# A change to a kernel

A Trainium2 kernel in raw Bass for eight cores. Each change is traced through the code before it is run; then its result is given, and at the end why.

## The inputs

From the reference program:

~~~python
kernel_name = 'mk_seq_preln_d2_jaxref_1024_8afe0c'
~~~

The reference program's inputs, by name, type and shape, before any split over the cores:

~~~text
L0_attn_x: float32 [8, 2048, 1024]
L0_attn_W_DQ: float32 [512, 64]
L0_attn_W_UQ: float32 [64, 512]
L0_attn_W_DKV: float32 [1024, 64]
L0_attn_W_UKV: float32 [128, 1024]
L0_attn_W_QR: float32 [64, 64]
L0_attn_W_KR: float32 [64, 64]
L0_attn_W_O: float32 [64, 64]
L0_attn_q_norm_w: float32 [64]
L0_attn_k_norm_w: float32 [64]
L0_ffn_weight: float32 [1024, 1024]
L1_attn_W_dq: float32 [256, 1024]
L1_attn_W_uq: float32 [1024, 256]
L1_attn_W_dkv: float32 [256, 1024]
L1_attn_W_uk: float32 [1024, 256]
L1_attn_W_uv: float32 [1024, 256]
L1_attn_W_o: float32 [1024, 1024]
L1_ffn_W1: float32 [1024, 4096]
L1_ffn_b1: float32 [4096]
L1_ffn_quantum_phases: float32 [4096]
L1_ffn_quantum_weights_real: float32 [4096]
L1_ffn_quantum_weights_imag: float32 [4096]
L1_ffn_W2: float32 [4096, 1024]
L1_ffn_b2: float32 [1024]
~~~

## The kernel

This version passes the check below. Parts that the changes do not touch are left out, as marked.

~~~python
import itertools
import math
import numpy as np
import concourse.bass as bass
import concourse.mybir as mybir
from concourse.bass_utils import run_bass_kernel_spmd
F32 = mybir.dt.float32
BF16 = mybir.dt.bfloat16
AF = mybir.ActivationFunctionType
OP = mybir.AluOpType
AX = mybir.AxisListType
T = 2048
D = 1024
NCH = 8
NQ = 4
QW = 512
# ... lines 17 to 29 left out
LO, HI = slice(0, 64), slice(64, 128)
# ... lines 31 to 34 left out
    def up(self, *step):
        self.n += 1
        assert (self.name, *step) not in self.counted
        self.counted[(self.name, *step)] = self.n
        return self.sem, 1
# ... lines 40 to 43 left out
    def at(self, *step):
        return self.sem, self.known[(self.name, *step)] if self.known else 1
def pair_steps():
    out = []
    for c in range(NCH):
        for qq in range(NQ):
# ... lines 50 to 52 left out
STEP = pair_steps()
NSTEP = len(STEP)
FIRST = {s[5]: n for n, s in enumerate(STEP) if s[2] == 0}
LAST = {s[5]: n for n, s in enumerate(STEP) if s[2] == 4 * s[1] + 3}
E_TURN = list(itertools.accumulate((1 if s[2] else 0 for s in STEP), initial=0))
E_USER = {E_TURN[n]: n for n, s in enumerate(STEP) if s[2]}
# ... lines 59 to 66 stand in the diff
        return None
    return (w - 2 + (t - 4) // 3, (t - 4) % 3) if qq == 2 else (w - 2 if qq == 1 else w - 1, t - 4)
class Kernel:
    def __init__(self, known):
        self.nc = bass.Bass("TRN2", target_bir_lowering=False, dynamic_dma_scratch_size=1024)
        self.counted = {}
        self.known = known
        self.declare_dram()
        self.allocate()
    def sig(self, name):
        return Sig(self.nc, name, self.counted, self.known)
    def declare_dram(self):
        self.dr = {}
        for name, shape, dt in (
# ... lines 81 to 87 left out
            self.dr[name] = self.nc.dram_tensor(name, shape, dt, kind="ExternalInput").ap()
        self.y_out = self.nc.dram_tensor("y_out", [T, D], F32, kind="ExternalOutput").ap()
# ... lines 90 to 93 left out
    def allocate(self):
        K = 1024
        self.XA = self.sb("XA", [128, NCH, T])
        self.X = [self.XA[:, c, :] for c in range(NCH)]
# ... lines 98 to 102 left out
        self.ALL1 = self.sb("ALL1", [128, 128])
        self.SM = self.sb("SM", [128, 64])
# ... lines 105 to 113 left out
        self.PSA = self.nc.alloc_psum_tensor("PS", [128, 8 * QW], F32)
        self.PS = [self.PSA[:, QW * i:QW * (i + 1)] for i in range(8)]
# ... lines 116 to 127 left out
        self.EQT, self.EKT, self.WOE2, self.BO, self.G2 = (
            self.ov(nm, [128, 128], F32, 90 * K + 512 * i) for i, nm in enumerate(("EQT", "EKT", "WOE2", "BO", "G2")))
# ... lines 130 to 141 left out
        self.SQ0, self.LNT0, self.RS0 = (
            (first[:], self.SCR[:, 1024 * i:1024 * (i + 1)]) for i, first in enumerate((self.SQ, self.LNT, self.RS)))
# ... lines 144 to 171 left out
        self.QK, self.VP = (qk0, qk1), (vp0, vp1)
        self.ZA, self.REC, self.TMP, self.LNZ = (za0, za1), (rec0, rec1), (tmp0, tmp1), (lnz0, self.TMPE)
# ... lines 174 to 203 left out
    def pe_entry(self, e):
# ... lines 205 to 208 left out
        self.pe_l0a_ov(e)
        self.pe_spread0(e, 0)
        self.pe_x(e, 2)
        self.pe_spread0(e, 1)
# ... lines 213 to 224 stand in the diff
    def pe_x(self, e, g):
        for c in range(NCH):
            n = 8 * g + c
            if n >= 4:
# ... lines 229 to 236 left out
    def pe_spread0(self, e, g):
        e.wait_ge(*self.pool.at("ones"))
        e.wait_ge(*self.dve.at("dge", g))
        if g:
            e.wait_ge(*self.act.at("rb", 0, g - 1))
        for k in range(2):
            mm = e.matmul(self.PS[4 + k][:], self.ALL1[:], self.DGE[g % 2][:, QW * k:QW * (k + 1)], start=True, stop=True)
        mm.then_inc(*self.pe.up("stats", g))
    def act_entry(self, e):
        e.wait_ge(*self.pool.at("ones"))
        e.activation(self.SM[:, 6:7], self.SM[:, 5:6], AF.Ln)
        self.act_x(e, 0)
        self.act_x(e, 1)
        self.act_stats(e, 0)
        self.act_x(e, 2)
        self.act_stats(e, 1)
        self.act_unit(e, 0, 0, 0)
# ... lines 254 to 264 stand in the diff
            n = 8 * g + c
            if n % 4 != 3:
                e.wait_ge(*self.pe.at("xT", n))
                e.activation(self.X[c][:, QW * g:QW * (g + 1)], self.PS[n % 4][:], AF.Copy).then_inc(*self.act.up("x", n))
# ... lines 269 to 271 left out
        e.activation(rs, self.MV[:, 8 * g + 1:8 * (g + 1):2], AF.Ln, bias=self.SM[:, 5:6]).then_inc(*self.act.up("rsd_ln", g))
        e.wait_ge(*self.act.at("rsd_ln", g))
        e.activation(rs, rs, AF.Exp, scale=-0.5).then_inc(*self.act.up("rsd", g))
    def act_stats(self, e, g):
        cols = slice(QW * g, QW * (g + 1))
        e.wait_ge(*self.pe.at("stats", g))
        e.activation(self.MU[:, cols], self.PS[4][:], AF.Copy)
        e.activation(self.RBC[:, cols], self.PS[5][:], AF.Copy).then_inc(*self.act.up("rb", 0, g))
    def dve_entry(self, e):
        for g in range(NQ):
# ... lines 282 to 292 left out
            for n in (8 * g + 3, 8 * g + 7):
                e.wait_ge(*self.pe.at("xT", n))
                e.tensor_copy(self.X[n % 8][:, QW * g:QW * (g + 1)], self.PS[3][:]).then_inc(*self.dve.up("x", n))
            if g == 1:
                self.dve_l0a_ov(e)
# ... lines 298 to 305 stand in the diff
        e.wait_ge(*self.dve.at("mv", g))
        e.wait_ge(*self.act.at("rsd", g))
        for i in range(4):
            tt = 4 * g + i
# ... lines 310 to 320 stand in the diff
        L, cols = ln // 2, slice(QW * qq, QW * (qq + 1))
        m, q = self.ln_banks(ln, qq)
        e.wait_ge(*self.pool.at("squares", L, 28 + qq))
        if qq >= 2:
# ... lines 325 to 329 left out
        for qq in which:
            self.act_ln_mean(e, ln, qq)
        for qq in which:
            self.act_ln_rstd(e, ln, qq)
    def pe_ln(self, e, qq):
        cols = slice(QW * qq, QW * (qq + 1))
# ... lines 336 to 341 left out
        for c in range(NCH):
            e.wait_ge(*self.pool.at("ff0", qq, c))
            e.matmul(self.PS[m][:], self.MEAN1[:], self.X[c][:, cols], start=(c == 0), stop=(c == 7))
# ... lines 345 to 349 left out
    def act_ln_squares(self, e, qq):
        for c in range(NCH):
            if c >= 2:
                e.wait_ge(*self.pe.at("ln_q", qq, c - 2))
            elif qq:
                e.wait_ge(*(self.pe.at("ln", 2, qq - 1) if c else self.pe.at("ln_q", qq - 1, 6)))
            e.wait_ge(*self.pool.at("ff0", qq, c))
            e.activation((self.RBF, self.TMPE)[c % 2], self.X[c][:, QW * qq:QW * (qq + 1)], AF.Square).then_inc(*self.act.up("ln_sq", qq, c))
    def act_ln_mean(self, e, ln, qq):
        cols = slice(QW * qq, QW * (qq + 1))
        m = self.ln_banks(ln, qq)[0]
        e.wait_ge(*self.pe.at("ln", ln, qq))
        e.activation(self.MU[:, cols], self.PS[m][:], AF.Copy).then_inc(*self.act.up("mu", ln, qq))
        e.activation(self.SA[:, cols], self.PS[m][:], AF.Square).then_inc(*self.act.up("ln_mu2", ln, qq))
    def act_ln_rstd(self, e, ln, qq):
        cols = slice(QW * qq, QW * (qq + 1))
        e.wait_ge(*self.dve.at("ln_var", ln, qq))
        e.activation(self.SA[:, cols], self.SA[:, cols], AF.Ln).then_inc(*self.act.up("ln_ln", ln, qq))
# ... lines 368 to 371 left out
    def dve_lnv(self, e, ln, qq):
        cols = slice(QW * qq, QW * (qq + 1))
        e.wait_ge(*self.act.at("ln_mu2", ln, qq))
        e.scalar_tensor_tensor(self.SA[:, cols], self.PS[self.ln_banks(ln, qq)[1]][:], LN_EPS, self.SA[:, cols],
                               OP.add, OP.subtract).then_inc(*self.dve.up("ln_var", ln, qq))
# ... lines 377 to 399 stand in the diff
        if u:
# ... lines 401 to 412 stand in the diff
                    e.wait_ge(*s)
    def pe_unit(self, e, L, c, u):
        self.pe_banks_free(e, L, c, u)
        if L:
            self.pe_unit1(e, c, u)
        else:
            self.pe_unit0(e, c, u)
    def pe_bsum(self, e, L, c):
# ... lines 421 to 426 stand in the diff
        if L:
            for u in range(N_UNIT[L]):
                self.pe_unit(e, L, 0, u)
        self.pe_bsum(e, L, 0)
        for n in range(0, NSTEP + 6, 2):
            for i in (n, n + 1):
                if i < NSTEP:
                    self.pe_scores(e, L, i)
            for i in (n - 2, n - 1):
                if 0 <= i < NSTEP:
                    self.pe_values(e, L, i)
            if n == NSTEP + 2:
# ... lines 439 to 442 left out
            if 4 <= n < NSTEP + 4 and n - 3 == LAST[STEP[n - 3][5]]:
                self.pe_zsum(e, L, STEP[n - 3][5])
            c, g = n // 40 + 1, n % 40 // 2
            if c < NCH:
                if UNIT_AT[L][g] is not None:
                    self.pe_unit(e, L, c, UNIT_AT[L][g])
                if g == BOUND_AT[L]:
                    self.pe_bsum(e, L, c)
        for qq in range(2, NQ):
            self.pe_lnf(e, 2 * L + 1, qq)
    def e_tile(self, L, n):
        return self.EB[E_TURN[n] % 4] if STEP[n][2] else self.ZA[L][STEP[n][5] % 2]
    def pe_scores(self, e, L, n):
        c, qq, t, kc, q0, w = STEP[n]
        qk, s = self.QK[L][c % 2], n % 2
        if n >= 2:
            e.wait_ge(*self.act.at("exp", L, n - 2))
        if n % 40 == 0:
            if L:
                e.wait_ge(*self.act.at("copy", 1, c, 3))
# ... lines 463 to 509 stand in the diff
                    self.act_square(e, L, sums_at(n)[0])
            if n == NSTEP + 2:
# ... lines 512 to 523 stand in the diff
        c, cols = w // 4, slice(QW * (w % 4), QW * (w % 4 + 1))
        e.wait_ge(*self.pool.at("xadd", L, w))
        if w > 4:
            e.wait_ge(*self.pool.at("squares", L, w - 1))
        e.activation(self.PT[:] if c else self.SQA[:, cols], self.X[c][:, cols], AF.Square).then_inc(*self.act.up("square", L, w))
    def act_exp(self, e, L, n):
        c, qq, t, kc, q0, w = STEP[n]
        if n % 40 == 0:
            e.wait_ge(*self.dve.at("negc", L, c))
        if t == 0 and w >= 2:
            e.wait_ge(*self.pe.at("Z", L, w - 2))
        if t and E_TURN[n] >= 4:
            prev = E_USER[E_TURN[n] - 4]
            e.wait_ge(*self.pe.at("PV", L, prev))
            e.wait_ge(*self.dve.at("zadd", L, prev))
        e.wait_ge(*self.pe.at("S", L, n))
# ... lines 540 to 549 stand in the diff
        e.activation(self.REC[L][:], self.LNZ[L][:], AF.Exp, scale=-1.0).then_inc(*self.act.up("rz", L, w))
    def pool_attn(self, e, L):
        if L == 0:
            for v in range(NQ):
                self.pool_nc(e, 0, v)
                if v:
                    self.pool_qmul(e, 0, v - 1)
            self.pool_qmul(e, 0, 3)
            for v in range(NQ):
                self.pool_nc(e, 1, v)
        for n in range(NSTEP):
            c, qq, t, kc, q0, w = STEP[n]
            if t < 4:
                tri = self.e_tile(L, n)[:, :, q0:q0 + 128]
                e.wait_ge(*self.act.at("exp", L, n))
                e.affine_select(tri, tri, [[0, 2], [1, 128]], OP.is_ge, 0.0, base=0, channel_multiplier=-1).then_inc(*self.pool.up("sel", L, n))
            if t == 3 and w:
                self.pool_xadd(e, L, w - 1)
            if sums_at(n):
                self.pool_sums(e, L, *sums_at(n))
# ... lines 570 to 577 stand in the diff
        for k in range(3):
            self.pool_sums(e, L, 31, k)
    def pool_sums(self, e, L, w, k):
        c, cols = w // 4, slice(QW * (w % 4), QW * (w % 4 + 1))
        x, s, q = self.X[c][:, cols], self.SA[:, cols], self.SQA[:, cols]
        if k == 0 and c:
# ... lines 584 to 586 left out
            e.tensor_tensor(s, s if c > 1 else self.X[0][:, cols], x, OP.add).then_inc(*self.pool.up("sum", L, w))
        if k == 2 and c:
# ... lines 589 to 591 left out
            e.tensor_tensor(q, q, self.PT[:], OP.add).then_inc(*self.pool.up("squares", L, w))
    def pool_xadd(self, e, L, w):
        x = self.X[w // 4][:, QW * (w % 4):QW * (w % 4 + 1)]
        e.wait_ge(*self.dve.at("ctx", L, w))
        e.tensor_tensor(x, x, self.TMP[L][w % 2][:], OP.add).then_inc(*self.pool.up("xadd", L, w))
    def dve_attn(self, e, L):
        if L:
            for p in range(8):
# ... lines 600 to 613 stand in the diff
                    self.dve_unit1(e, c, g)
                else:
                    self.dve_unit0(e, c, g)
                if g == BOUND_AT[L] - 1:
                    self.dve_bsq(e, L, c)
                if g == BOUND_AT[L]:
                    self.dve_negc(e, L, c)
# ... lines 621 to 633 stand in the diff
            self.dve_bmax(e, 1, c, 2 * u)
            self.dve_bmax(e, 1, c, 2 * u + 1)
    def dve_zadd(self, e, L, n):
        c, qq, t, kc, q0, w = STEP[n]
        if t == 0:
            return
        z = self.ZA[L][w % 2][:, :, q0:QW]
        e.wait_ge(*(self.pool.at("sel", L, n) if t < 4 else self.act.at("exp", L, n)))
        if t == 1:
            e.wait_ge(*self.pe.at("PV", L, n - 1))
# ... lines 644 to 654 stand in the diff
        else:
            e.wait_ge(*(self.dve.at("kadd", c, p - 4) if p >= 4 else self.pool.at("qmul", c, p)))
        col = 32 + 8 * (c % 2) + p
        e.tensor_reduce(self.SM[:, col:col + 1], self.QK[L][c % 2][:, p // 4, QW * (p % 4):QW * (p % 4 + 1)], AX.X, OP.max,
                        apply_absolute_value=True).then_inc(*self.dve.up("bmax", L, c, p))
    def dve_bsq(self, e, L, c):
        i = c % 2
        e.wait_ge(*self.dve.at("bmax", L, c, 7))
        e.tensor_reduce(self.SM[:, 48 + 2 * i:50 + 2 * i], self.SM[:, 32 + 8 * i:40 + 8 * i].rearrange("p (a b) -> p a b", a=2), AX.X, OP.max).then_inc(*self.dve.up("bmax2", L, c))
        e.wait_ge(*self.dve.at("bmax2", L, c))
        e.tensor_tensor(self.SM[:, 52 + 2 * i:54 + 2 * i], self.SM[:, 48 + 2 * i:50 + 2 * i], self.SM[:, 48 + 2 * i:50 + 2 * i], OP.mult).then_inc(*self.dve.up("bsq", L, c))
    def dve_negc(self, e, L, c):
        i = c % 2
        e.wait_ge(*self.pe.at("bsum", L, c))
        e.tensor_reduce(self.SM[:, 58 + i:59 + i], self.PS[6][0:128, 0:2], AX.X, OP.add).then_inc(*self.dve.up("bsum2", L, c))
        e.wait_ge(*self.dve.at("bsum2", L, c))
        if c >= 2:
            e.wait_ge(*self.act.at("exp", L, 40 * (c - 1) - 1))
        e.tensor_scalar(self.SM[:, 56 + i:57 + i], self.SM[:, 58 + i:59 + i], -0.5, -43.0, OP.mult, OP.max).then_inc(*self.dve.up("negc", L, c))
    def sp_l0a(self, e):
        e.wait_ge(*self.dve.at("diag"))
        for i, tn in enumerate((self.EQT, self.EKT, self.WOE2, self.G2)):
            e.dma_start(out=tn[64:128, 64:128], in_=self.STG[:, 64 * i:64 * (i + 1)]).then_inc(*self.diag_ld.up16("all"))
    def pool_ones(self, e):
# ... lines 679 to 681 left out
        e.memset(self.SM[:, 5:6], LN_EPS).then_inc(*self.pool.up("ones"))
# ... lines 683 to 687 left out
        e.memset(self.BO[64:128, 64:128], 1.0).then_inc(*self.pool.up("blocks"))
# ... lines 689 to 691 left out
        for ch in range(4):
            e.matmul(self.PS[6][0:64, 0:64], self.W_DQ[:, 64 * ch:64 * (ch + 1)], self.W_UQ[:, 64 * ch:64 * (ch + 1)], start=(ch == 0), stop=(ch == 3))
        for ch in range(8):
            e.matmul(self.PS[6][0:64, 64:128], self.W_DKV[:, 64 * ch:64 * (ch + 1)], self.W_UKV[:, 128 * ch:128 * ch + 64], start=(ch == 0), stop=(ch == 7))
        for ch in range(8):
            mm = e.matmul(self.PS[6][0:64, 128:192], self.W_UKV[:, 128 * ch + 64:128 * (ch + 1)], self.W_DKV[:, 64 * ch:64 * (ch + 1)], start=(ch == 0), stop=(ch == 7))
        mm = e.matmul(self.PS[6][0:64, 192:256], self.W_KR, self.W_QR, start=True, stop=True)
# ... lines 699 to 707 left out
    def dve_l0a_ov(self, e):
# ... lines 709 to 713 left out
        for i, tn in enumerate((self.EQT, self.EKT, self.WOE2, self.G2)):
# ... lines 715 to 717 left out
        e.tensor_single_scalar(self.SM[:, 3:4], self.QNW, HD ** -0.5, OP.mult).then_inc(*self.dve.up("sm3"))
        e.wait_ge(*self.dve.at("sm3"))
        e.tensor_tensor(self.SM[:, 2:3], self.SM[:, 3:4], self.KNW, OP.mult).then_inc(*self.dve.up("w0a"))
    def pool_nc(self, e, c, v):
        cols = slice(QW * v, QW * (v + 1))
# ... lines 723 to 727 left out
        if c >= 2:
            e.wait_ge(*self.pe.at("unit", c - 2, 11))
        e.tensor_tensor(nc, self.X[c][:, cols], self.MU[:, cols], OP.subtract).then_inc(*self.pool.up("nc_sub", c, v))
# ... lines 731 to 775 stand in the diff
            before = n - 1 if c else v - 2
            if before >= 0:
                e.wait_ge(*self.pool.at("qmul", before // 4, before % 4))
# ... lines 779 to 800 stand in the diff
            e.dma_start(out=self.WPA[:, 256 * ch:256 * (ch + 1)], in_=self.dr["wuq1"][128 * ch:128 * (ch + 1), :]).then_inc(*self.wpa_ld.up16("uq"))
        for ch in range(4):
            e.dma_start(out=self.W0[ch][:], in_=self.dr["w0T"][128 * ch:128 * (ch + 1), :]).then_inc(*self.w0_ld[ch].up16(ch))
        e.wait_ge(*self.pe.at("PV", 0, 279))
        for ch in range(8):
            e.dma_start(out=self.WPB[:, 256 * ch:256 * (ch + 1)], in_=self.dr["wuk1"][128 * ch:128 * (ch + 1), :]).then_inc(*self.wpb_ld.up16("uk"))
        e.wait_ge(*self.pool.at("xadd", 0, 31))
        for ch in range(4, 8):
# ... lines 809 to 811 left out
        for ch in range(2):
            e.dma_start(out=self.WPA[:, 1024 * ch:1024 * (ch + 1)], in_=self.dr["wdq1"][128 * ch:128 * (ch + 1), :]).then_inc(*self.wpa_ld.up16("dq"))
        for ch in range(8):
# ... lines 815 to 822 left out
        for k, (nm, nch) in enumerate((("b1", 32), ("b2", 8), ("qwr", 32), ("th1", 32), ("qwi", 32))):
# ... lines 824 to 830 left out
    def pe_latent_a(self, e):
# ... lines 832 to 835 left out
        e.wait_ge(*self.dve.at("bsum2", 0, 7))
# ... lines 837 to 841 left out
    def act_latent_a(self, e):
        e.wait_ge(*self.pe.at("at", 1))
        for m in range(2):
            e.activation(self.AT[m][:], self.PS[6][:, 256 * m:256 * (m + 1)], AF.Copy).then_inc(*self.act.up("at", m))
    def pe_l0f(self, e):
        e.wait_ge(*self.dve.at("wabs", 7))
        e.matmul(self.PS[7][0:128, 0:8], self.ALL1[:], self.SM[:, 20:28], start=True, stop=True).then_inc(*self.pe.up("wsum"))
# ... lines 849 to 876 left out
        for qq in range(NQ):
# ... lines 878 to 894 left out
    def pe_spread(self, e, qq):
# ... lines 896 to 898 left out
        e.matmul(self.PS[6][:], self.ALL1[:], self.DG[0][:], start=True, stop=True).then_inc(*self.pe.up("rab", qq))
# ... lines 900 to 902 left out
        e.matmul(self.PS[7][:], self.ALL1[:], self.DG[1][:], start=True, stop=True).then_inc(*self.pe.up("asb", qq))
    def pe_ff0(self, e, qq, ms):
        for m in ms:
# ... lines 906 to 911 left out
            for kc in range(8):
                if m == 0:
                    e.wait_ge(*self.dve.at("aq", qq, kc))
                    if qq == 0:
                        e.wait_ge(*self.dve.at("wq", kc))
# ... lines 917 to 919 left out
    def act_l0f(self, e):
        for m in range(2):
            e.wait_ge(*self.pe.at("kef", m))
            for nn in range(2):
                e.activation(self.KEF[m][:, 512 * nn:512 * (nn + 1)], self.PS[2 + nn][:], AF.Copy).then_inc(*self.act.up("kef", m, nn))
        self.act_abs(e, 0)
        for nn in range(2):
            e.wait_ge(*self.pe.at("vef", nn, 1))
            for m in range(2):
                e.activation(self.VEF[m][:, 512 * nn:512 * (nn + 1)], self.PS[2 + m][:], AF.Copy).then_inc(*self.act.up("vef", nn, m))
            if nn == 0:
                self.act_asb(e, 0)
        for qq in (1, 2):
# ... lines 933 to 939 left out
        for qq in (1, 2, 3):
# ... lines 941 to 953 left out
    def act_asb(self, e, qq):
# ... lines 955 to 957 left out
        e.activation(self.ASB[qq % 2][:], self.PS[7][:], AF.Copy).then_inc(*self.act.up("asb", qq))
    def pool_l0f(self, e):
        for qq in range(NQ):
# ... lines 961 to 966 left out
    def pool_centre(self, e, qq, c):
        cols = slice(QW * qq, QW * (qq + 1))
# ... lines 969 to 974 left out
        e.tensor_tensor(self.DC[qq % 2][c], self.X[c][:, cols], self.MU[:, cols], OP.subtract).then_inc(*self.pool.up("dc", qq, c))
    def pool_ff0(self, e, qq):
        for m in range(NCH):
            x = self.X[m][:, QW * qq:QW * (qq + 1)]
            e.wait_ge(*self.dve.at("ff0", qq, m))
            e.tensor_tensor(x, x, self.SC[2 + m % 2][:], OP.add).then_inc(*self.pool.up("ff0", qq, m))
    def dve_l0f(self, e):
        for ch in range(8):
            e.wait_ge(*self.w0_ld[ch].at(ch))
            e.tensor_reduce(self.SM[:, 20 + ch:21 + ch], self.W0[ch][:], AX.X, OP.add, apply_absolute_value=True).then_inc(*self.dve.up("wabs", ch))
        e.wait_ge(*self.pe.at("wsum"))
        e.tensor_reduce(self.SM[:, 28:29], self.PS[7][0:128, 0:8], AX.X, OP.add).then_inc(*self.dve.up("wmean"))
        e.wait_ge(*self.dve.at("wmean"))
        e.tensor_scalar(self.SM[:, 29:30], self.SM[:, 28:29], 1.0 / (1024.0 * 1024.0), 1e-8, OP.mult, OP.add).then_inc(*self.dve.up("wscale"))
# ... lines 989 to 991 left out
        e.tensor_single_scalar(self.SM[:, 19:20], self.SM[:, 29:30], -1.0 / 127.0, OP.mult).then_inc(*self.dve.up("wthr"))
        e.wait_ge(*self.dve.at("wthr"))
        for ch in range(8):
# ... lines 995 to 997 left out
            e.tensor_scalar(up[:], self.W0[ch][:], self.SM[:, 30:31], None, OP.is_gt).then_inc(*self.dve.up("wup", ch))
            e.wait_ge(*self.dve.at("wup", ch))
            e.scalar_tensor_tensor(self.WQ[:, 1024 * ch:1024 * (ch + 1)], self.W0[ch][:], self.SM[:, 31:32], up[:], OP.is_lt, OP.subtract).then_inc(*self.dve.up("wq", ch))
        self.dve_amax(e, 0)
        self.dve_scales(e, 0)
        for qq in range(NQ):
# ... lines 1004 to 1008 left out
            for m in range(NCH):
# ... lines 1010 to 1018 left out
                e.tensor_tensor(self.SC[2 + m % 2][:], self.PS[m % 3][:], self.ASB[qq % 2][:], OP.mult).then_inc(*self.dve.up("ff0", qq, m))
    def dve_amax(self, e, qq):
        cols = slice(QW * qq, QW * (qq + 1))
# ... lines 1022 to 1032 left out
        e.tensor_tensor(am[:], am[:], self.RBC[:, cols], OP.mult).then_inc(*self.dve.up("amr", qq))
    def dve_scales(self, e, qq):
# ... lines 1035 to 1038 left out
        e.tensor_reduce(self.SM[:, a], self.PS[4][:].rearrange("p (i t) -> p i t", i=4), AX.X, OP.max).then_inc(*self.dve.up("am", qq))
        e.wait_ge(*self.dve.at("am", qq))
        e.tensor_single_scalar(self.SM[:, a], self.SM[:, a], 1e-8, OP.add).then_inc(*self.dve.up("ascale", qq))
        e.wait_ge(*self.dve.at("ascale", qq))
        e.reciprocal(self.SM[:, r], self.SM[:, a])
        e.tensor_scalar_mul(self.SM[:, s], self.SM[:, a], self.SM[:, 19:20]).then_inc(*self.dve.up("ainv", qq))
        e.wait_ge(*self.dve.at("ainv", qq))
        e.tensor_single_scalar(self.SM[:, r], self.SM[:, r], 127.0, OP.mult).then_inc(*self.dve.up("a127", qq))
# ... lines 1047 to 1053 left out
    def dve_quant(self, e, qq):
        cols = slice(QW * qq, QW * (qq + 1))
# ... lines 1056 to 1058 left out
        e.tensor_tensor(self.FBC[:], self.PS[6][:], self.RBC[:, cols], OP.mult).then_inc(*self.dve.up("fb", qq))
        e.wait_ge(*self.dve.at("fb", qq))
        for c in range(NCH):
            d = self.DC[qq % 2][c]
            e.tensor_tensor(d, d, self.FBC[:], OP.mult).then_inc(*self.dve.up("z", qq, c))
# ... lines 1064 to 1069 left out
            e.tensor_scalar(self.AQW[qq % 2][:, QW * c:QW * (c + 1)], d, MAGIC, MAGIC, OP.add, OP.subtract).then_inc(*self.dve.up("aq", qq, c))
    def sp_l1a(self, e):
        e.wait_ge(*self.dve.at("aq", 3, 7))
        for ch in range(8):
            e.dma_start(out=self.WA[0][:, 256 * ch:256 * (ch + 1)], in_=self.dr["wdq1T"][128 * ch:128 * (ch + 1), :]).then_inc(*self.w1a_ld.up16("down"))
        e.wait_ge(*self.pe.at("ff0", 3, 7))
        for ch in range(8):
            e.dma_start(out=self.WA[1][:, 256 * ch:256 * (ch + 1)], in_=self.dr["wdkv1T"][128 * ch:128 * (ch + 1), :]).then_inc(*self.w1a_ld.up16("down"))
        e.wait_ge(*self.dve.at("ff0", 3, 7))
        for ch in range(2):
            e.dma_start(out=self.WUQT[:, 1024 * ch:1024 * (ch + 1)], in_=self.dr["wuq1T"][128 * ch:128 * (ch + 1), :]).then_inc(*self.w1b_ld.up16("up"))
    def act_l1a(self, e):
        e.wait_ge(*self.w1b_ld.at("up"))
        e.activation(self.WUQT[:], self.WUQT[:], AF.Copy, scale=0.125).then_inc(*self.act.up("wuqt"))
    def pe_l1a_down(self, e):
        e.wait_ge(*self.w1a_ld.at("down"))
        for qq in range(NQ):
# ... lines 1087 to 1098 left out
        for qq in range(NQ):
# ... lines 1100 to 1108 left out
    def dve_xn1(self, e, qq, c):
        cols = slice(QW * qq, QW * (qq + 1))
# ... lines 1111 to 1116 left out
        e.tensor_tensor(t[:], self.X[c][:, cols], self.MU[:, cols], OP.subtract).then_inc(*self.dve.up("xs1", qq, c))
        e.wait_ge(*self.dve.at("xs1", qq, c))
        e.tensor_tensor(t[:], t[:], self.RBC[:, cols], OP.mult).then_inc(*self.dve.up("xn1", qq, c))
    def pe_unit1(self, e, c, u):
# ... lines 1121 to 1123 left out
        for i in range(2):
# ... lines 1125 to 1133 left out
            else:
                for j in range(4):
                    kc = 4 * v + j
# ... lines 1137 to 1140 left out
    def act_unit1(self, e, c, u):
        cols = slice(1024 * (u % 2), 1024 * (u % 2 + 1))
        dst = self.VP[1][c % 2][:, cols] if u >= 4 else self.QK[1][c % 2][:, u // 2, cols]
        e.wait_ge(*self.pe.at("unit1", c, u))
        e.activation(dst, self.PSA[:, 6 * QW:8 * QW], AF.Copy).then_inc(*self.act.up("copy", 1, c, u))
# ... lines 1146 to 1151 left out
    def dve_l1f_angles(self, e):
# ... lines 1153 to 1158 left out
        e.scalar_tensor_tensor(A[:, 64:96], V[:, 64:96], 0.1, V[:, 0:32], OP.mult, OP.add).then_inc(*self.dve.up("angles"))
        e.wait_ge(*self.dve.at("angles"))
        e.tensor_single_scalar(N, A, INV2PI, OP.mult).then_inc(*self.dve.up("angles_t"))
        e.wait_ge(*self.dve.at("angles_t"))
        e.tensor_scalar(N, N, MAGIC, MAGIC, OP.add, OP.subtract).then_inc(*self.dve.up("angles_n"))
        e.wait_ge(*self.dve.at("angles_n"))
        e.scalar_tensor_tensor(A, N, -TPI_HI, A, OP.mult, OP.add).then_inc(*self.dve.up("angles_hi"))
        e.wait_ge(*self.dve.at("angles_hi"))
        e.scalar_tensor_tensor(A, N, -TPI_LO, A, OP.mult, OP.add).then_inc(*self.dve.up("angles_lo"))
        e.wait_ge(*self.dve.at("angles_lo"))
        e.tensor_single_scalar(V[:, 0:32], A[:, 64:96], INV2PI, OP.mult).then_inc(*self.dve.up("offsets"))
# ... lines 1170 to 1172 left out
    def dve_l1f_phases(self, e):
# ... lines 1174 to 1176 left out
        e.tensor_tensor(S[:, 32:64], S[:, 224:256], V[:, 104:136], OP.mult).then_inc(*self.dve.up("ph_a"))
        e.wait_ge(*self.dve.at("ph_a"))
        e.tensor_tensor(S[:, 0:32], S[:, 0:32], S[:, 32:64], OP.add).then_inc(*self.dve.up("ph_b"))
        e.wait_ge(*self.dve.at("ph_b"))
        e.scalar_tensor_tensor(V[:, 32:64], S[:, 0:32], 0.1, V[:, 32:64], OP.mult, OP.mult).then_inc(*self.dve.up("phases"))
    def sp_l1f(self, e):
        e.wait_ge(*self.pe.at("PV", 1, 279))
# ... lines 1184 to 1199 left out
    def act_wh(self, e, g):
        if g < 64 * NQ:
# ... lines 1202 to 1204 left out
            e.activation(self.WH[g % 3][:], self.WF[g % 3][:], AF.Copy).then_inc(*self.act.up("wh", g))
# ... lines 1206 to 1209 left out
    def act_turns(self, e, qq, fc):
# ... lines 1211 to 1214 left out
        e.activation(self.TB[n % 4][:], self.PS[fc % 4][:], AF.Identity, bias=self.VEC[:, fc:fc + 1],
                     scale=0.1 * INV2PI).then_inc(*self.act.up("turns", n))
# ... lines 1217 to 1219 left out
    def act_ach(self, e, n):
        qq, fc = n // NFC, n % NFC
# ... lines 1222 to 1224 left out
        e.activation(self.ACH[:, QW * fc:QW * (fc + 1)], self.TB[n % 4][:], AF.Copy).then_inc(*self.act.up("ach", n))
    def act_xnh(self, e, qq, c):
# ... lines 1227 to 1229 left out
        e.activation(self.XNH[:, QW * c:QW * (c + 1)], self.XT[c % 2][:], AF.Copy).then_inc(*self.act.up("xnh", qq, c))
# ... lines 1231 to 1317 left out
        cols = slice(QW * qq, QW * (qq + 1))
# ... lines 1319 to 1333 left out
        for qq in range(NQ):
# ... lines 1335 to 1342 left out
        for qq in range(NQ):
# ... lines 1344 to 1362 left out
        for kc in range(8):
# ... lines 1364 to 1464 left out
    first = Kernel({})
    first.build()
    return Kernel(first.counted).build()
def _host_inputs(inputs, core):
    f32 = np.float32
    x = np.ascontiguousarray(np.asarray(inputs["L0_attn_x"])[core]).astype(
        f32, copy=False)
# ... lines 1472 to 1517 left out
~~~

## The check

Each version is built for the chip and then run in the instruction-level simulator with its race detector on. The run must end, and the outputs must be finite and agree with the reference within bounds. A version can fail by a data race, a semaphore race, a deadlock, NaN or inf, wrong values, a read of memory that it has not written, or a refusal by the build. The simulator fills memory that was never written with NaN and refuses most reads of bytes that still belong to an earlier tile.

## Change 1, to the kernel above

~~~diff
--- before.py
+++ after.py
@@ -59,8 +59,12 @@
 UNIT_AT = ((None, None, 0, None, 1, 2, 3, None, 4, 5, 6, 7, 8, None, 9, 10, 11, None, None, None),
            (None, None, 0, None, 1, None, 2, None, 3, None, None, None, 4, None, None, None, 5, None, None, None))
 N_UNIT = (12, 6)
+KIND0 = (("raw", 0), ("ss", 0), ("raw", 1), ("ss", 1), ("g", 0), ("v", 0),
+         ("raw", 2), ("ss", 2), ("raw", 3), ("ss", 3), ("g", 1), ("v", 1))
+FIRST_PAIR_AFTER = {1: 0, 4: 1, 3: 2, 6: 4, 5: 3, 7: 6, 8: 5, 10: 7, 9: 8, 11: 9}
 BOUND_AT = (18, 14)
 Z_AT = [(LAST[w] + 3) // 2 for w in range(32)]
+WINDOW_ENDED = {LAST[w]: w for w in range(32)}
 def sums_at(n):
     c, qq, t, kc, q0, w = STEP[n]
     if w < 2 or not 4 <= t < (10 if qq == 2 else 7):
@@ -213,12 +217,12 @@
         self.pe_unit(e, 0, 0, 0)
         self.pe_x(e, 3)
         self.pe_unit(e, 0, 0, 1)
+        self.pe_unit(e, 0, 0, 2)
+        self.pe_spread0(e, 2)
+        self.pe_unit(e, 0, 0, 4)
         self.pe_unit(e, 0, 0, 3)
-        self.pe_spread0(e, 2)
-        self.pe_unit(e, 0, 0, 2)
-        self.pe_unit(e, 0, 0, 4)
         self.pe_spread0(e, 3)
-        for u in (6, 5, 7, 9, 8, 10, 11):
+        for u in (6, 5, 7, 8, 10, 9, 11):
             self.pe_unit(e, 0, 0, u)
     def x_turned(self, n):
         return self.dve if n % 4 == 3 else self.act
@@ -254,11 +258,10 @@
         self.act_x(e, 3)
         self.act_unit(e, 0, 0, 1)
         self.act_stats(e, 2)
+        self.act_unit(e, 0, 0, 2)
         self.act_unit(e, 0, 0, 3)
-        self.act_unit(e, 0, 0, 2)
-        self.act_unit(e, 0, 0, 4)
         self.act_stats(e, 3)
-        for u in (6, 5, 7, 9, 8, 10, 11):
+        for u in (6, 5, 7, 8, 9, 11):
             self.act_unit(e, 0, 0, u)
     def act_x(self, e, g):
         for c in range(NCH):
@@ -298,8 +301,12 @@
             if g == 0:
                 e.wait_ge(*self.ident_ld.at("i"))
             self.dve_diag(e, g)
-        for v in range(NQ):
-            self.dve_unit0_first(e, v)
+        for h in range(2):
+            for v in (2 * h, 2 * h + 1):
+                self.dve_kmul(e, 0, v)
+            for v in (2 * h, 2 * h + 1):
+                self.dve_kadd(e, 0, v)
+            self.dve_bmax0(e, 0, h)
     def dve_diag(self, e, g):
         if g >= 2:
             e.wait_ge(*self.pe.at("stats", g - 2))
@@ -310,11 +317,6 @@
             e.tensor_scalar_mul(self.DGE[g % 2][:, 128 * i:128 * (i + 1)], self.I128[:], self.MV[:, 2 * tt:2 * tt + 1])
             mm = e.tensor_scalar_mul(self.DGE[g % 2][:, QW + 128 * i:QW + 128 * (i + 1)], self.I128[:], self.RSD[:, tt:tt + 1])
         mm.then_inc(*self.dve.up("dge", g))
-    def dve_unit0_first(self, e, v):
-        self.dve_kmul(e, 0, v)
-        self.dve_kadd(e, 0, v)
-        self.dve_bmax(e, 0, 0, v)
-        self.dve_bmax(e, 0, 0, 4 + v)
     def ln_banks(self, ln, qq):
         return (3, 5) if ln == 2 else (2 * (qq % 2), 2 * (qq % 2) + 1)
     def pe_lnf(self, e, ln, qq):
@@ -377,23 +379,21 @@
     def units_done(self, L, c, u):
         if L:
             return [self.act.at("copy", 1, c, u)]
-        if u % 3 == 0:
-            return [self.act.at("sq", c, u // 3)]
-        if u % 3 == 1:
-            return [self.act.at("lnr", c, u // 3)]
-        return [self.act.at("v", c, u // 3), self.dve.at("kadd", c, u // 3)]
-    def banks0(self, c, v):
-        return 2 if c == 0 and v % 2 else 6
+        kind, v = KIND0[u]
+        if kind == "g":
+            return [self.dve.at("kadd", c, 2 * v + 1)]
+        return [self.act.at({"raw": "sq", "ss": "lnr", "v": "v"}[kind], c, v)]
+    def banks0(self, c, u):
+        return 2 if c == 0 and u in (2, 3, 5, 8, 9, 11) else 6
+    def z_read(self, L, g):
+        w = max((w for w in range(32) if Z_AT[w] <= g), default=None)
+        return [] if w is None else [self.dve.at("zs", L, w)]
     def pe_banks_free(self, e, L, c, u):
         if L == 0 and c == 0:
-            v = u // 3
-            if u % 3:
-                for s in self.units_done(0, 0, u - 1):
+            if u in FIRST_PAIR_AFTER:
+                for s in self.units_done(0, 0, FIRST_PAIR_AFTER[u]):
                     e.wait_ge(*s)
-            elif v >= 2:
-                for s in self.units_done(0, 0, u - 4):
-                    e.wait_ge(*s)
-            elif v == 1:
+            elif u == 2:
                 e.wait_ge(*self.act.at("x", 30))
                 e.wait_ge(*self.dve.at("x", 31))
             return
@@ -401,12 +401,10 @@
             for s in self.units_done(L, c, u - 1):
                 e.wait_ge(*s)
         if c:
-            g = 20 * (c - 1) + UNIT_AT[L].index(u)
+            for s in self.z_read(L, 20 * (c - 1) + UNIT_AT[L].index(u)):
+                e.wait_ge(*s)
             if UNIT_AT[L].index(u) > BOUND_AT[L]:
                 e.wait_ge(*self.dve.at("bsum2", L, c))
-            for w in range(32):
-                if Z_AT[w] < g and (w == 31 or Z_AT[w + 1] >= g):
-                    e.wait_ge(*self.act.at("lnz", L, w))
             if u == 0:
                 e.wait_ge(*self.dve.at("bsum2", L, c - 1))
                 for s in self.units_done(L, c - 1, N_UNIT[L] - 1):
@@ -421,6 +419,8 @@
         e.wait_ge(*self.dve.at("bsq", L, c))
         last = N_UNIT[L] - 1 if c == 0 or not L else 4
         for s in self.units_done(L, c, last):
+            e.wait_ge(*s)
+        for s in self.z_read(L, 20 * (c - 1) + BOUND_AT[L]):
             e.wait_ge(*s)
         e.matmul(self.PS[6][0:128, 0:2], self.ALL1[:], self.SM[:, 52 + 2 * (c % 2):54 + 2 * (c % 2)], start=True, stop=True).then_inc(*self.pe.up("bsum", L, c))
     def pe_attn(self, e, L):
@@ -463,47 +463,46 @@
             else:
                 e.wait_ge(*self.dve.at("kadd", c, 3))
                 e.wait_ge(*self.pool.at("qmul", c, 3))
-                e.wait_ge(*self.act.at("v", c, 3))
-        for half, rows in enumerate((LO, HI)):
-            mm = e.matmul(self.PSA[:, 1024 * s + 512 * half + q0:1024 * s + 512 * (half + 1)],
-                          qk[rows, 1, 128 * kc:128 * (kc + 1)], qk[rows, 0, QW * qq + q0:QW * (qq + 1)],
-                          start=True, stop=True)
+                e.wait_ge(*self.act.at("v", c, 1))
+        for k0, keys in ((0, LO), (64, HI)):
+            for half, rows in enumerate((LO, HI)):
+                mm = e.matmul(self.PSA[keys, 1024 * s + 512 * half + q0:1024 * s + 512 * (half + 1)],
+                              qk[rows, 1, 128 * kc + k0:128 * kc + k0 + 64], qk[rows, 0, QW * qq + q0:QW * (qq + 1)],
+                              start=True, stop=True)
         mm.then_inc(*self.pe.up("S", L, n))
     def pe_values(self, e, L, n):
         c, qq, t, kc, q0, w = STEP[n]
         if t == 0:
-            if w >= 2:
-                e.wait_ge(*self.dve.at("ctx", L, w - 2))
+            if w:
+                e.wait_ge(*self.dve.at("csum", L, w - 1))
             if qq == 0:
-                e.wait_ge(*(self.act.at("copy", 1, c, 5) if L else self.act.at("v", c, 3)))
+                e.wait_ge(*(self.act.at("copy", 1, c, 5) if L else self.act.at("v", c, 1)))
         e.wait_ge(*(self.pool.at("sel", L, n) if t < 4 else self.act.at("exp", L, n)))
         for half, rows in enumerate((LO, HI)):
-            mm = e.matmul(self.PS[4 + w % 2][rows, q0:QW], self.VP[L][c % 2][:, 128 * kc + 64 * half:128 * kc + 64 * (half + 1)],
-                          self.e_tile(L, n)[:, half, q0:QW], start=(t == 0), stop=(t == 4 * qq + 3))
+            for i, keys in enumerate((LO, HI)):
+                mm = e.matmul(self.PS[4 + i][rows, q0:QW], self.VP[L][c % 2][keys, 128 * kc + 64 * half:128 * kc + 64 * (half + 1)],
+                              self.e_tile(L, n)[keys, half, q0:QW], start=(t == 0), stop=(t == 4 * qq + 3))
         mm.then_inc(*self.pe.up("PV", L, n))
     def pe_zsum(self, e, L, w):
         if w:
-            e.wait_ge(*self.act.at("lnz", L, w - 1))
-        g = Z_AT[w]
-        c = g // 20 + 1
-        if c < NCH:
-            u = max((v for v in UNIT_AT[L][:g % 20] if v is not None), default=None)
-            if u is not None:
-                for s in self.units_done(L, c, u):
-                    e.wait_ge(*s)
-        if w % 4 == 3 or w < 2:
-            if w // 4 + (w % 4 == 3) < NCH:
-                for s in self.units_done(L, w // 4 + (w % 4 == 3), N_UNIT[L] - 1):
-                    e.wait_ge(*s)
+            e.wait_ge(*self.dve.at("zs", L, w - 1))
+        c, g = Z_AT[w] // 20 + 1, Z_AT[w] % 20
+        begun = [u for u in UNIT_AT[L][:g] if u is not None] if c < NCH else []
+        for s in self.units_done(L, c, begun[-1]) if begun else self.units_done(L, min(c, NCH) - 1, N_UNIT[L] - 1):
+            e.wait_ge(*s)
+        e.wait_ge(*self.dve.at("bsum2", L, c if c < NCH and g > BOUND_AT[L] else min(c, NCH) - 1))
+        if L == 0 and w == 31:
+            e.wait_ge(*self.act.at("at", 1))
         e.wait_ge(*self.dve.at("zadd", L, LAST[w]))
         for half, rows in enumerate((LO, HI)):
-            mm = e.matmul(self.PS[7][rows, :], self.ALL1[:, 0:64], self.ZA[L][w % 2][:, half, :], start=True, stop=True)
+            for i, keys in enumerate((LO, HI)):
+                mm = e.matmul(self.PS[6 + i][rows, :], self.ALL1[keys, 0:64], self.ZA[L][w % 2][keys, half, :], start=True, stop=True)
         mm.then_inc(*self.pe.up("Z", L, w))
     def act_attn(self, e, L):
         if L:
             for u in range(N_UNIT[L]):
                 self.act_unit(e, L, 0, u)
-        for n in range(NSTEP + 6):
+        for n in range(NSTEP + 8):
             if n < NSTEP:
                 self.act_exp(e, L, n)
                 if sums_at(n) and sums_at(n)[1] == 1:
@@ -512,12 +511,11 @@
                 if L == 0:
                     self.act_latent_a(e)
                 self.act_lnf(e, 2 * L + 1, (0, 1))
-            if n % 2:
-                if 4 <= n < NSTEP + 4 and n - 3 >= 0 and n - 4 < NSTEP and n - 4 == LAST[STEP[n - 4][5]]:
-                    self.act_rz(e, L, STEP[n - 4][5])
-                c, g = n // 40 + 1, n % 40 // 2
-                if c < NCH and UNIT_AT[L][g] is not None:
-                    self.act_unit(e, L, c, UNIT_AT[L][g])
+            if n - 6 in WINDOW_ENDED:
+                self.act_rz(e, L, WINDOW_ENDED[n - 6])
+            c, g = n // 40 + 1, n % 40 // 2
+            if n % 2 and c < NCH and UNIT_AT[L][g] is not None:
+                self.act_unit(e, L, c, UNIT_AT[L][g])
         self.act_square(e, L, 31)
         self.act_lnf(e, 2 * L + 1, (2, 3))
     def act_square(self, e, L, w):
@@ -540,10 +538,8 @@
         src = self.PSA[:, 1024 * (n % 2):1024 * (n % 2 + 1)].rearrange("p (h q) -> p h q", h=2)
         e.activation(self.e_tile(L, n)[:, :, q0:QW], src[:, :, q0:QW], AF.Exp, bias=self.SM[:, 56 + c % 2:57 + c % 2]).then_inc(*self.act.up("exp", L, n))
     def act_rz(self, e, L, w):
-        e.wait_ge(*self.pe.at("Z", L, w))
-        if w:
-            e.wait_ge(*self.act.at("rz", L, w - 1))
-        e.activation(self.LNZ[L][:], self.PS[7][:], AF.Ln).then_inc(*self.act.up("lnz", L, w))
+        e.wait_ge(*self.dve.at("zs", L, w))
+        e.activation(self.LNZ[L][:], self.LNZ[L][:], AF.Ln).then_inc(*self.act.up("lnz", L, w))
         e.wait_ge(*self.act.at("lnz", L, w))
         if w:
             e.wait_ge(*self.dve.at("ctx", L, w - 1))
@@ -570,8 +566,8 @@
             if L == 0 and n % 2:
                 g = n % 40 // 2
                 u = UNIT_AT[0][g - 1] if g else None
-                if c + 1 < NCH and u is not None and u % 3 == 1:
-                    self.pool_qmul(e, c + 1, u // 3)
+                if c + 1 < NCH and u is not None and KIND0[u][0] == "ss":
+                    self.pool_qmul(e, c + 1, KIND0[u][1])
                 if c + 2 < NCH and g in (3, 7, 13, 18):
                     self.pool_nc(e, c + 2, (3, 7, 13, 18).index(g))
         self.pool_xadd(e, L, 31)
@@ -600,14 +596,18 @@
                 self.dve_bmax(e, 1, 0, p)
         self.dve_bsq(e, L, 0)
         self.dve_negc(e, L, 0)
-        for n in range(NSTEP + 6):
+        for n in range(NSTEP + 8):
+            if n - 1 in WINDOW_ENDED:
+                self.dve_csum(e, L, WINDOW_ENDED[n - 1])
             if n < NSTEP:
                 self.dve_zadd(e, L, n)
             if n == NSTEP + 2:
                 for qq in range(2):
                     self.dve_lnv(e, 2 * L + 1, qq)
-            if n % 2 and 4 <= n < NSTEP + 4 and n - 4 == LAST[STEP[n - 4][5]]:
-                self.dve_ctx(e, L, STEP[n - 4][5])
+            if n - 4 in WINDOW_ENDED:
+                self.dve_zs(e, L, WINDOW_ENDED[n - 4])
+            if n - 7 in WINDOW_ENDED:
+                self.dve_ctx(e, L, WINDOW_ENDED[n - 7])
             c, g = n // 40 + 1, n % 40 // 2
             if c < NCH and n % 2:
                 if L:
@@ -621,13 +621,18 @@
         for qq in range(2, NQ):
             self.dve_lnv(e, 2 * L + 1, qq)
     def dve_unit0(self, e, c, g):
-        u = UNIT_AT[0][g]
-        if u is not None and u % 3 == 1:
-            self.dve_kmul(e, c, u // 3)
-        if u is not None and u % 3 == 2:
-            self.dve_kadd(e, c, u // 3)
-            self.dve_bmax(e, 0, c, u // 3)
-            self.dve_bmax(e, 0, c, 4 + u // 3)
+        kind, v = KIND0[UNIT_AT[0][g]] if UNIT_AT[0][g] is not None else (None, None)
+        if kind == "ss":
+            self.dve_kmul(e, c, v)
+        if kind == "g":
+            self.dve_kadd(e, c, 2 * v)
+            self.dve_kadd(e, c, 2 * v + 1)
+        if kind == "v":
+            self.dve_bmax0(e, c, v)
+    def dve_bmax0(self, e, c, h):
+        for v in (2 * h, 2 * h + 1):
+            self.dve_bmax(e, 0, c, v)
+            self.dve_bmax(e, 0, c, 4 + v)
     def dve_unit1(self, e, c, g):
         u = UNIT_AT[1][g]
         if u is not None and u < 4:
@@ -644,11 +649,21 @@
         else:
             e.wait_ge(*self.dve.at("zadd", L, n - 1))
         e.tensor_tensor(z, z, self.e_tile(L, n)[:, :, q0:QW], OP.add).then_inc(*self.dve.up("zadd", L, n))
-    def dve_ctx(self, e, L, w):
-        e.wait_ge(*self.act.at("rz", L, w))
+    def dve_csum(self, e, L, w):
+        e.wait_ge(*self.pe.at("PV", L, LAST[w]))
         if w >= 2:
             e.wait_ge(*self.pool.at("xadd", L, w - 2))
-        e.tensor_tensor(self.TMP[L][w % 2][:], self.PS[4 + w % 2][:], self.REC[L][:], OP.mult).then_inc(*self.dve.up("ctx", L, w))
+        e.tensor_tensor(self.TMP[L][w % 2][:], self.PS[4][:], self.PS[5][:], OP.add).then_inc(*self.dve.up("csum", L, w))
+    def dve_zs(self, e, L, w):
+        e.wait_ge(*self.pe.at("Z", L, w))
+        if w:
+            e.wait_ge(*self.act.at("rz", L, w - 1))
+        e.tensor_tensor(self.LNZ[L][:], self.PS[6][:], self.PS[7][:], OP.add).then_inc(*self.dve.up("zs", L, w))
+    def dve_ctx(self, e, L, w):
+        t = self.TMP[L][w % 2]
+        e.wait_ge(*self.act.at("rz", L, w))
+        e.wait_ge(*self.dve.at("csum", L, w))
+        e.tensor_tensor(t[:], t[:], self.REC[L][:], OP.mult).then_inc(*self.dve.up("ctx", L, w))
     def dve_bmax(self, e, L, c, p):
         if L:
             e.wait_ge(*self.act.at("copy", 1, c, p // 2))
@@ -731,45 +746,54 @@
         e.wait_ge(*self.pool.at("nc_sub", c, v))
         e.tensor_tensor(nc, nc, self.RBC[:, cols], OP.mult).then_inc(*self.pool.up("nc", c, v))
     def pe_unit0(self, e, c, u):
-        v = u // 3
+        kind, v = KIND0[u]
         nc = self.NC[c % 2]
-        b = self.banks0(c, v)
+        b = self.banks0(c, u)
         sq = self.SQ0[1 if b == 2 else 0]
         cols = slice(QW * v, QW * (v + 1))
         if c == 0 and u == 0:
             e.wait_ge(*self.diag_ld.at("all"))
             e.wait_ge(*self.dve.at("w0a"))
             e.wait_ge(*self.pool.at("blocks"))
-        if u % 3 == 0:
+        turns = ((0, LO), (1, HI), (1, LO), (0, HI))
+        if kind == "raw":
             e.wait_ge(*self.pool.at("nc", c, v))
-            e.matmul(self.PS[b][:], self.EQT[:], nc[:, cols], start=True, stop=True)
-            mm = e.matmul(self.PS[b + 1][:], self.EKT[:], nc[:, cols], start=True, stop=True)
-        elif u % 3 == 1:
-            for i in range(2):
-                mm = e.matmul(self.PS[b + i][:], self.BO[:], sq[:, QW * i:QW * (i + 1)], start=True, stop=True)
+            for i, hd in turns:
+                mm = e.matmul(self.PS[b + i][hd, :], (self.EQT, self.EKT)[i][hd, hd], nc[hd, cols], start=True, stop=True)
+        elif kind == "ss":
+            for i, hd in turns:
+                mm = e.matmul(self.PS[b + i][hd, :], self.BO[hd, hd], sq[hd, QW * i:QW * (i + 1)], start=True, stop=True)
+        elif kind == "g":
+            e.wait_ge(*self.pool.at("nc", c, 2 * v + 1))
+            for i, hd in turns:
+                mm = e.matmul(self.PS[b + i][hd, :], self.G2[hd, hd], nc[hd, QW * (2 * v + i):QW * (2 * v + i + 1)], start=True, stop=True)
         else:
-            e.matmul(self.PS[b][:], self.G2[:], nc[:, cols], start=True, stop=True)
-            for i in range(4):
-                mm = e.matmul(self.PS[b + 1][:, 128 * i:128 * (i + 1)], nc[:, QW * v + 128 * i:QW * v + 128 * (i + 1)], self.WOE2[:], start=True, stop=True)
+            for ch in range(8):
+                for t0, tok in ((0, LO), (64, HI)):
+                    for i, hd in enumerate((LO, HI)):
+                        k0 = 128 * (8 * v + ch) + t0
+                        mm = e.matmul(self.PS[b + i][tok, 64 * ch:64 * (ch + 1)], nc[hd, k0:k0 + 64], self.WOE2[hd, hd], start=True, stop=True)
         mm.then_inc(*self.pe.up("unit", c, u))
     def act_unit(self, e, L, c, u):
         if L:
             self.act_unit1(e, c, u)
             return
-        v = u // 3
+        kind, v = KIND0[u]
+        if kind == "g":
+            return
         cols = slice(QW * v, QW * (v + 1))
-        b = self.banks0(c, v)
+        b = self.banks0(c, u)
         both = self.PSA[:, b * QW:(b + 2) * QW]
         alt = 1 if b == 2 else 0
         e.wait_ge(*self.pe.at("unit", c, u))
         if c == 0 and u == 0:
             e.wait_ge(*self.dve.at("mv", 1))
-        if c == 0 and u == 2:
+        if c == 0 and u == 5:
             e.wait_ge(*self.dve.at("mv", 2))
-        if u % 3 == 0:
+        if kind == "raw":
             e.activation(self.QK[0][c % 2][:, :, cols], both.rearrange("p (h q) -> p h q", h=2), AF.Copy).then_inc(*self.act.up("raw", c, v))
             e.activation(self.SQ0[alt], both, AF.Square).then_inc(*self.act.up("sq", c, v))
-        elif u % 3 == 1:
+        elif kind == "ss":
             n = 4 * c + v
             e.activation(self.LNT0[alt], both, AF.Ln, bias=self.SM[:, 4:5], scale=1.0 / HD).then_inc(*self.act.up("lnr", c, v))
             e.wait_ge(*self.act.at("lnr", c, v))
@@ -779,22 +803,23 @@
                 e.wait_ge(*self.dve.at("kmul", before // 4, before % 4))
             e.activation(self.RS0[alt], self.LNT0[alt], AF.Exp, scale=-0.5).then_inc(*self.act.up("rs", c, v))
         else:
-            e.activation(self.VP[0][c % 2][:, cols], self.PS[b + 1][:], AF.Copy).then_inc(*self.act.up("v", c, v))
+            out = self.VP[0][c % 2][:, 1024 * v:1024 * (v + 1)].rearrange("p (k h d) -> p h k d", h=2, d=64)
+            e.activation(out, both.rearrange("p (h k d) -> p h k d", h=2, d=64), AF.Copy).then_inc(*self.act.up("v", c, v))
     def pool_qmul(self, e, c, v):
         q = self.QK[0][c % 2][:, 0, QW * v:QW * (v + 1)]
         e.wait_ge(*self.act.at("rs", c, v))
-        e.tensor_tensor(q, q, self.RS0[self.banks0(c, v) == 2][:, 0:QW], OP.mult).then_inc(*self.pool.up("qmul", c, v))
+        e.tensor_tensor(q, q, self.RS0[c == 0 and v % 2][:, 0:QW], OP.mult).then_inc(*self.pool.up("qmul", c, v))
     def dve_kmul(self, e, c, v):
         k = self.QK[0][c % 2][:, 1, QW * v:QW * (v + 1)]
         e.wait_ge(*self.act.at("rs", c, v))
-        e.scalar_tensor_tensor(k, k, self.SM[:, 2:3], self.RS0[self.banks0(c, v) == 2][:, QW:2 * QW], OP.mult, OP.mult).then_inc(*self.dve.up("kmul", c, v))
+        e.scalar_tensor_tensor(k, k, self.SM[:, 2:3], self.RS0[c == 0 and v % 2][:, QW:2 * QW], OP.mult, OP.mult).then_inc(*self.dve.up("kmul", c, v))
     def dve_kadd(self, e, c, v):
         k = self.QK[0][c % 2][:, 1, QW * v:QW * (v + 1)]
-        e.wait_ge(*self.pe.at("unit", c, 3 * v + 2))
+        e.wait_ge(*self.pe.at("unit", c, 4 if v < 2 else 10))
         e.wait_ge(*self.dve.at("kmul", c, v))
-        e.scalar_tensor_tensor(k, self.PS[self.banks0(c, v)][:], self.SM[:, 3:4], k, OP.mult, OP.add).then_inc(*self.dve.up("kadd", c, v))
+        e.scalar_tensor_tensor(k, self.PS[6 + v % 2][:], self.SM[:, 3:4], k, OP.mult, OP.add).then_inc(*self.dve.up("kadd", c, v))
     def sp_l0f(self, e):
-        e.wait_ge(*self.act.at("v", 7, 3))
+        e.wait_ge(*self.act.at("v", 7, 1))
         e.wait_ge(*self.dve.at("kmul", 7, 3))
         e.wait_ge(*self.pool.at("qmul", 7, 3))
         for ch in range(8):
~~~

### Trace

**Step 1. The diff in order.**
- Constants: `KIND0` renames the twelve layer-0 units (raw, ss, g, v); `FIRST_PAIR_AFTER` and `WINDOW_ENDED` are new.
- `pe_entry`, `act_entry`, `dve_entry`: new unit orders for chunk 0, and kmul, kadd and bmax in halves.
- `units_done`, `banks0`, `z_read`, `pe_banks_free`, `pe_bsum`: guards of banks 2, 3, 6 and 7.
- `pe_scores`, `pe_values`, `pe_zsum`: 64-row matmuls. Values now fill banks 4 and 5 by key half, and Z fills banks 6 and 7.
- `act_attn`, `act_rz`: rz moves to `n - 6`, with Ln in place on `LNZ`.
- `pool_attn`: the qmul position goes by kind.
- `dve_attn`: `csum` at `n - 1`, `zs` at `n - 4`, `ctx` at `n - 7` (it was `n - 4`).
- `pe_unit0`, `act_unit`, `pool_qmul`, `dve_kadd`, `sp_l0f`: follow the new units.

**Step 2. Chunk 0 orders.** PE runs 0,1,2,spread2,4,3,spread3,6,5,7,8,10,9,11. ACT runs 0,1,stats2,2,3,stats3,6,5,7,8,9,11. Could a cycle form?
- Unit 2 waits `x` 30 and 31 and `nc(0,1)`, all before spread2.
- Unit 4 waits `lnr(0,0)`, which ACT raises in unit 1.
- Unit 3 waits `sq(0,1)`, from ACT unit 2.
- Unit 6 waits `kadd(0,1)`. That needs `rs(0,1)` from ACT unit 3 and PE unit 4, both earlier.
- Pool's `nc(0,3)` needs statistics 3, which PE produces before unit 6.

No cycle appears in the printed lines. Banks match: `banks0` gives 2 for units 2,3,5,8,9,11, and `RS0[c == 0 and v % 2]` picks the same alternate for ss units 3 and 9. g uses banks 6 and 7, as `self.PS[6 + v % 2]` reads.

**Step 3. Row tiles in PSUM.** Do two row tiles write one bank × quadrant?
- Scores: bank 2s+half is written only from rows `half`.
- Values and Z: bank 4+i or 6+i is written only from keys i.
- v: bank b+i comes from row half i only.
- raw, ss and g: bank b receives LO rows to output partitions 0–63 and HI rows to 64–127. These are different quadrants, and the Trainium skill's PSUM page reports the row-tile error for one bank × quadrant; for pairs of two engines it reports different quadrants of one bank as clean.

Accumulation in `pe_values` starts at `t == 0` in each bank and half, so flags stay separate per quadrant.

**Step 4. Banks 6 and 7 shared by Z, units and bsum.** Windows have 4, 8, 12 and 16 steps, since `LAST` is at `t == 4*qq+3` and a chunk spans 40. Thus `LAST` = 3, 11, 23, 39, and Z comes at g = 3, 7, 13 and 1 of the next chunk. `UNIT_AT[0]` is None at all four. Units wait `z_read`; Z waits the latest begun unit and the right `bsum2`. For w=31, `Z_AT` is 161, so c=9, and `min(c, NCH) - 1` is 7; the extra `at` wait covers bank 6. Latent_a writes bank 6 at n=322, and its waits are partly left out; by then PE has waited `exp` 319, which ACT issues after rz(30) and so after `zs` 30. Ordered.

**Step 5. New VectorE operands.** `csum` is `tensor_tensor(self.TMP..., self.PS[4][:], self.PS[5][:], OP.add)`, and `zs` adds `PS[6]` and `PS[7]`. Both tensor inputs are in PSUM. The skill's PSUM page says a VectorE instruction may take at most one, and that the chip reads the second as zeros with no error reported. That would drop keys 64–127 of every key block from both numerator and denominator, giving finite wrong values. Whether the builder refuses it is not shown. This is a fault in its own right, to be ranked against what follows.

**Step 6. The later `ctx`.** Who waits on `ctx`? ACT does in `act_rz(w)`, for `ctx` of w-1, and Pool does: `if t == 3 and w: self.pool_xadd(e, L, w - 1)`, and `pool_xadd` waits `ctx(L, w - 1)`. Pool's queue stops there until it is met.

First trip, w=1: steps 4–11. Pool at n=7 waits `ctx(0)`. DVE issues that at n = 3+7 = 10. Before it DVE does zadd 8, 9 and 10, which are t=4,5,6 and wait `exp`, not `sel`. ACT issues `rz(0)` at n=9, after `zs(0)` at DVE n=7. Those finish. Closed for this window.

w=2 and w=3: windows of 12 and 16 steps, so the trips to t=6 also need only `exp`. Closed likewise.

**Step 7. The short window, w=4.** `LAST[3]` is 39; w=4 is chunk 1, qq=0, steps 40–43, and w=5 begins at step 44.
- Pool at n=43 (t=3) issues `sel` 43, then waits `ctx(0, 3)`.
- DVE gives `ctx(0,3)` at `n - 7 in WINDOW_ENDED`, so n=46, and after that iteration's `dve_zadd(46)`.
- DVE n=43: zadd 43 waits `sel` 43, available; `zs(3)` follows.
- DVE n=44: `csum(4)` waits `PV` 43 and `xadd(2)`, both reachable; zadd 44 returns at t=0.
- DVE n=45: zadd 45 has t=1, and the line is `self.pool.at("sel", L, n) if t < 4`. It waits `sel` 45.
- Pool issues `sel` 45 only in iteration 45, behind the `xadd(3)` of iteration 43.

So Pool waits DVE's n=46 while DVE at n=45 waits Pool's n=45.

**Step 8. Can another reading undo it?** Lines 50–52, which fill STEP, are left out, but `for qq in range(NQ)`, `n % 40`, and `w // 4`, `w % 4` used as chunk and column fix the order and lengths. In the version before, `ctx` came at n = LAST+4 = 43, after zadd 43 only, so Pool was released before any t=1 step of the next window. The move by three steps is what crosses the four-step window. `sel` 45 has no other issuer, and `ctx(3)` has one position. The cycle holds on every schedule.

**Step 9. Remaining places.** `LNZ` reuse: `zs(w)` waits `rz(w-1)`, so the in-place Ln is protected. `TMP`: `csum(w)` waits `xadd(w-2)`. PV of the next window waits `csum(w-1)`. For layer 0, `sp_l0f` waits `v(7,1)`, the last v unit. These close.

**Step 10. Weighing.** The Pool–DVE cycle at n=43 to 46 of layer 0 is certain and stops the run before any output can be compared. The doubled PSUM inputs would spoil values, but a stopped run shows none; a refusal at build is possible but unsupported by any printed line. The forecast is a deadlock at window 4.

Verdict before the run: it deadlocks (chance of passing: 3 in 100).

### Result

The version was refused by the build.

~~~text
AssertionError: tensor_tensor: in0 and in1 cannot both be in PSUM; an instruction reads at most one non-scalar input from PSUM (copy one to SBUF first)
  line 1484, in build: block.vector(self.run_dve)
  line 1457, in run_dve: self.dve_attn(e, 0)
  line 601, in dve_attn: self.dve_csum(e, L, WINDOW_ENDED[n - 1])
  line 656, in dve_csum: e.tensor_tensor(self.TMP[L][w % 2][:], self.PS[4][:], self.PS[5][:], OP.add).then_inc(*self.dve.up("csum", L, w))
~~~

## Trying a fix

Step 5 found it: in0 and in1 are `self.PS[4][:]` and `self.PS[5][:]` in `dve_csum`, line 656. `dve_zs` repeats it; both now copy one bank to SBUF first. Steps 7 and 8 hold too, and `act_square` at t=5 closes another cycle, so `rz` and `ctx` move to `n - 5`.

~~~diff
--- before.py
+++ after.py
@@ -512,6 +512,6 @@
                     self.act_latent_a(e)
                 self.act_lnf(e, 2 * L + 1, (0, 1))
-            if n - 6 in WINDOW_ENDED:
-                self.act_rz(e, L, WINDOW_ENDED[n - 6])
+            if n - 5 in WINDOW_ENDED:
+                self.act_rz(e, L, WINDOW_ENDED[n - 5])
             c, g = n // 40 + 1, n % 40 // 2
             if n % 2 and c < NCH and UNIT_AT[L][g] is not None:
@@ -607,6 +607,6 @@
             if n - 4 in WINDOW_ENDED:
                 self.dve_zs(e, L, WINDOW_ENDED[n - 4])
-            if n - 7 in WINDOW_ENDED:
-                self.dve_ctx(e, L, WINDOW_ENDED[n - 7])
+            if n - 5 in WINDOW_ENDED:
+                self.dve_ctx(e, L, WINDOW_ENDED[n - 5])
             c, g = n // 40 + 1, n % 40 // 2
             if c < NCH and n % 2:
@@ -654,10 +654,15 @@
         if w >= 2:
             e.wait_ge(*self.pool.at("xadd", L, w - 2))
-        e.tensor_tensor(self.TMP[L][w % 2][:], self.PS[4][:], self.PS[5][:], OP.add).then_inc(*self.dve.up("csum", L, w))
+        t = self.TMP[L][w % 2]
+        e.tensor_copy(t[:], self.PS[4][:]).then_inc(*self.dve.up("csum_copy", L, w))
+        e.wait_ge(*self.dve.at("csum_copy", L, w))
+        e.tensor_tensor(t[:], t[:], self.PS[5][:], OP.add).then_inc(*self.dve.up("csum", L, w))
     def dve_zs(self, e, L, w):
         e.wait_ge(*self.pe.at("Z", L, w))
         if w:
             e.wait_ge(*self.act.at("rz", L, w - 1))
-        e.tensor_tensor(self.LNZ[L][:], self.PS[6][:], self.PS[7][:], OP.add).then_inc(*self.dve.up("zs", L, w))
+        e.tensor_copy(self.LNZ[L][:], self.PS[6][:]).then_inc(*self.dve.up("zs_copy", L, w))
+        e.wait_ge(*self.dve.at("zs_copy", L, w))
+        e.tensor_tensor(self.LNZ[L][:], self.LNZ[L][:], self.PS[7][:], OP.add).then_inc(*self.dve.up("zs", L, w))
     def dve_ctx(self, e, L, w):
         t = self.TMP[L][w % 2]
~~~

Each add now has one PSUM input, and its signal still follows both bank reads. `ctx` 3 comes at n=44, before `zadd` 45 waits `sel` 45. `rz` 2 and `ctx` 2 come at 28, before ACT's `square` 2 at 29 waits `xadd` 2. `zs` at `n - 4` needs only `exp` of that step, so `rz` at `n - 5` is reachable. Aliasing of scratch tiles and left-out waits remain the risk, so a pass is somewhat likelier than not. Chance of passing: 62 in 100.

The patched version passed the check.

The pass confirms that the sums now build. The patched version was not run on a chip, and the two `n - 5` moves were not tested alone. The patch cures the fault, at the price of one more DVE copy and wait per sum. The forecast's "needs only `exp` of that step" is false: `dve_zs` waits `Z` and, for w > 0, `rz` of w-1, and zadd 43 ahead of it waits `sel` 43.

## Why change 1 failed

The rule is that a `tensor_tensor` may take only one of its two tensor inputs from PSUM. The PSUM page of the Trainium skill states it for VectorE instructions. Before the change `dve_ctx` multiplied one PSUM bank by `REC`, and `act_rz` read `self.PS[7]` alone. Since the build refuses the version, no program exists and nothing reaches a chip.

The printed lines hold a second fault, which no run showed. A queue that waits for a result must not stand ahead of an instruction that the result needs. For w=2, ACT at n=29 issues `act_square(2)`, which waits `xadd` 2. Pool's `xadd` 2 waits `ctx` 2, and that waits `rz` 2, which ACT issues later in the same iteration. Moving `rz` alone is not enough: DVE would reach `ctx` 2 at n=30 behind zadd 30, which waits `exp` 30, behind the same square. Before the change both came at `n - 4`, that is n=27.

The trace in hindsight. Step 5 found the operands and the rule, but added "Whether the builder refuses it is not shown", and step 10 ranked the deadlock first. A breach of an operand rule stands in the instruction itself. It can be refused while the instruction is issued, before any semaphore wait is executed, so it should have been ranked first.

The cycle of steps 7 and 8 was not run, but it holds by the printed lines. The patched version issues `ctx(0, 3)` at n=44, ahead of zadd 45, so Pool's `xadd` 3 no longer keeps `sel` 45 from it.

Step 6's "Closed likewise" is wrong for the add of w=2, made in window 3. It followed only the `exp` waits of DVE and left out `act_square`, which stands before `act_rz` in ACT's iteration 29. That cycle comes before window 4, so step 10's "a deadlock at window 4" names the later of the two. For the same reason step 7's "both reachable" is false for `xadd(2)`.

To carry over. When a change gives a VectorE instruction new operands, for example to join an accumulator that it split into two PSUM banks, count the tensor inputs that the instruction takes from PSUM, and rank such an operand fault ahead of any ordering fault that needs the program to exist. When it also moves a result later, follow every queue that waits for that result, ACT's as well as Pool's.
